# A change to a kernel

A Trainium2 kernel in raw Bass. Each change is traced through the code before it is run; then its result is given, and at the end why.

## The inputs

From the reference program:

~~~python
kernel_name = 'mk_sandwich_d1_jaxref_r4_c14b80'
_drawn_inputs = setup_inputs
def setup_inputs(seed: int=0):
    np.random.seed(seed)
    _w = jnp.asarray
    def _L0_attn_setup():
        import jax, jax.numpy as jnp
        import numpy as np
        D_MODEL = 256
        N_HEADS = 16
        HEAD_DIM = D_MODEL // N_HEADS
        MAX_LEN = 512
        BATCH = 2
        SEQ = 512
        key = jax.random.key(seed)
        ks = jax.random.split(key, 10)
        s = 1.0 / np.sqrt(D_MODEL)
        inp = {'x': jax.random.normal(ks[0], (BATCH, SEQ, D_MODEL), dtype=jnp.float32), 'Wq': jax.random.uniform(ks[1], (D_MODEL, D_MODEL), jnp.float32, -s, s), 'bq': jax.random.uniform(ks[2], (D_MODEL,), jnp.float32, -s, s), 'Wk': jax.random.uniform(ks[3], (D_MODEL, D_MODEL), jnp.float32, -s, s), 'bk': jax.random.uniform(ks[4], (D_MODEL,), jnp.float32, -s, s), 'Wv': jax.random.uniform(ks[5], (D_MODEL, D_MODEL), jnp.float32, -s, s), 'bv': jax.random.uniform(ks[6], (D_MODEL,), jnp.float32, -s, s), 'Wo': jax.random.uniform(ks[7], (D_MODEL, D_MODEL), jnp.float32, -s, s), 'bo': jax.random.uniform(ks[8], (D_MODEL,), jnp.float32, -s, s), 'rel_emb': jax.random.normal(ks[9], (MAX_LEN * 2 - 1, HEAD_DIM), dtype=jnp.float32)}
        return inp
    _L0_attn_in = _L0_attn_setup()
    def _L0_ffn_setup():
        import jax, jax.numpy as jnp
        import numpy as np
        B, S, D = (8, 1024, 256)
        E, R, K = (6, 16, 2)
        key = jax.random.key(seed)
        ks = jax.random.split(key, 9)
        sc = 0.02
        return {'x': jax.random.normal(ks[0], (B, S, D), jnp.float32), 'base_W': jax.random.normal(ks[1], (D, D), jnp.float32) * sc, 'base_b': jax.random.normal(ks[2], (D,), jnp.float32) * sc, 'shared_A': jax.random.normal(ks[3], (R, D), jnp.float32) * sc, 'shared_B': jax.random.normal(ks[4], (D, R), jnp.float32) * sc, 'routed_A': jax.random.normal(ks[5], (E, R, D), jnp.float32) * sc, 'routed_B': jax.random.normal(ks[6], (E, D, R), jnp.float32) * sc, 'router_W': jax.random.normal(ks[7], (E, D), jnp.float32) * sc, 'router_b': jax.random.normal(ks[8], (E,), jnp.float32) * sc}
    _L0_ffn_in = _L0_ffn_setup()
    _d = {'L0_attn_x': _L0_attn_in['x'], 'L0_attn_Wq': _L0_attn_in['Wq'], 'L0_attn_bq': _L0_attn_in['bq'], 'L0_attn_Wk': _L0_attn_in['Wk'], 'L0_attn_bk': _L0_attn_in['bk'], 'L0_attn_Wv': _L0_attn_in['Wv'], 'L0_attn_bv': _L0_attn_in['bv'], 'L0_attn_Wo': _L0_attn_in['Wo'], 'L0_attn_bo': _L0_attn_in['bo'], 'L0_attn_rel_emb': _L0_attn_in['rel_emb'], 'L0_ffn_base_W': _L0_ffn_in['base_W'], 'L0_ffn_base_b': _L0_ffn_in['base_b'], 'L0_ffn_shared_A': _L0_ffn_in['shared_A'], 'L0_ffn_shared_B': _L0_ffn_in['shared_B'], 'L0_ffn_routed_A': _L0_ffn_in['routed_A'], 'L0_ffn_routed_B': _L0_ffn_in['routed_B'], 'L0_ffn_router_W': _L0_ffn_in['router_W'], 'L0_ffn_router_b': _L0_ffn_in['router_b']}
    _x0 = _d['L0_attn_x']
    _d['L0_attn_x'] = jax.random.normal(jax.random.fold_in(jax.random.key(seed), 1), (16, 1024, 256), dtype=_x0.dtype)
    del _x0
    return _d
def setup_inputs(seed=0):
    import zlib
    import numpy as np
    out = dict(_drawn_inputs(seed))
    spreads = {}
    factors = {}
    for name, (base, spread) in spreads.items():
        noise = np.random.default_rng([zlib.crc32(name.encode()), seed]).standard_normal(out[name].shape)
        drawn = base * np.exp(spread * noise) if base else spread * noise
        out[name] = jnp.asarray(drawn.astype(out[name].dtype))
    for name, factor in factors.items():
        out[name] = (out[name] * factor).astype(out[name].dtype)
    return out
~~~

## The kernel

This version passes the check below. Parts that the changes do not touch are left out, as marked.

~~~python
from contextlib import ExitStack
import numpy as np
import concourse.bass as bass
from concourse import mybir
B, L, D = 16, 1024, 256
H, HD = 16, 16
MAX_LEN = 512
NREL = 2 * MAX_LEN - 1
E, R = 6, 16
P = 128
NT = B * L // P
TPB = L // P
JC = L // P
NJP = JC // 2
IW = 32
NI = P // IW
NG = NJP * NI
ROWS = 96
SPLIT = (0, 0, 1)
SPLIT_ST = (0, 1, 0)
TWC = 3 * P
OCT = 8
RP = 3
# ... lines 24 to 26 left out
NU = 2 * L
NA = R + E * R
NH = NA + E
EPS = 1e-5
# ... lines 31 to 34 left out
def sandwich_kernel(nc, x, wqT, bq, wkT, bk, wvT, bv, woT, bo, relT, baseT, base_b,
                    shAT, shBT, roAT, roBT, rtT, rtb, out):
    f32, f16 = mybir.dt.float32, mybir.dt.float16
    ALU = mybir.AluOpType
    ACT = mybir.ActivationFunctionType
# ... lines 40 to 46 stand in the diff
        def sb(name, shape, dt=f32):
            return ctx.enter_context(nc.sbuf_tensor(name, shape, dt))
        def sem(name):
            return ctx.enter_context(nc.semaphore(name))
        ident = sb("ident", [P, P])
        ident16 = sb("ident16", [P, P], f16)
# ... lines 53 to 55 left out
        mhalf = sb("mhalf", [P, 1])
        eps = sb("eps", [P, 1])
        one = sb("one", [P, 1])
        w_q = sb("w_q", [P, 2, D])
        w_k = sb("w_k", [P, 2, D])
        w_v = sb("w_v", [P, 2, D])
        w_o = sb("w_o", [P, 2, D])
        w_base = sb("w_base", [P, 2, D])
        w_a = sb("w_a", [P, 2, NH])
        w_b = sb("w_b", [NA, D])
        w_q2 = sb("w_q2", [P, 2, 2, D], f16)
        w_k2 = sb("w_k2", [P, 2, 2, D], f16)
        w_v2 = sb("w_v2", [P, 2, 2, D], f16)
        w_o2 = sb("w_o2", [P, 2, 2, D], f16)
        w_base2 = sb("w_base2", [P, 2, 2, D], f16)
        w_a2 = sb("w_a2", [P, 2, 2, NH], f16)
        w_b2 = sb("w_b2", [NA, 2, D], f16)
        b_qk = sb("b_qk", [P, 4])
        b_v = sb("b_v", [P, D])
        b_o = sb("b_o", [P, D])
        b_base = sb("b_base", [P, D])
        b_rt = sb("b_rt", [P, E])
        relf = sb("relf", [HD, NREL])
        tf = sb("tf", [HD, NU + OCT - 1])
        th = sb("th", [HD, NU + OCT - 1], f16)
        tl = sb("tl", [HD, NU + OCT - 1], f16)
        tw = sb("tw", [P, RP, NJP, TWC], f16)
        ks = sb("ks", [ROWS, H // 2, L], f16)
        vs = sb("vs", [P, JC, H, 32])
        raw = sb("raw", [P, RP, H, P], f16)
        qm = sb("qm", [ROWS, 2, H, P], f16)
        rm = sb("rm", [P, NI, IW // OCT, RN * H], f16)
        prob = sb("prob", [P, 2, 2, H, P])
# ... lines 89 to 98 left out
        osum = sb("osum", [P, H, 17])
        rden = sb("rden", [P, H])
# ... lines 101 to 106 stand in the diff
        xT2 = sb("xT2", [P, 2, 2, P], f16)
        st0 = sb("st0", [P, 6])
        mv0 = sb("mv0", [P, 2])
        ve0 = sb("ve0", [P, 1])
        rs0 = sb("rs0", [P, 1])
        qkf = sb("qkf", [P, 4, P])
        qkb = sb("qkb", [P, 4, P])
        qkh = sb("qkh", [P, 4, P], f16)
        qkl = sb("qkl", [P, 4, P], f16)
        vf = sb("vf", [P, D])
        vpad = sb("vpad", [P, H, 32])
# ... lines 118 to 121 left out
        x1 = sb("x1", [P, D])
# ... lines 123 to 125 left out
        x1T2 = sb("x1T2", [P, 2, 2, P], f16)
        st1 = sb("st1", [P, 6])
        mv1 = sb("mv1", [P, 2])
        ve1 = sb("ve1", [P, 1])
        rs1 = sb("rs1", [P, 1])
        st2 = sb("st2", [P, 6])
        mv2 = sb("mv2", [P, 2])
        ve2 = sb("ve2", [P, 1])
        rs2 = sb("rs2", [P, 1])
        st3 = sb("st3", [P, 6])
        mv3 = sb("mv3", [P, 2])
# ... lines 137 to 158 left out
        y2 = sb("y2", [P, D])
        y2n = sb("y2n", [P, D])
        res = sb("res", [P, D])
        sc = ctx.enter_context(nc.psum_tensor("sc", [P, 6, 512], f32))
        pw = ctx.enter_context(nc.psum_tensor("pw", [P, 512], f32))
# ... lines 164 to 167 left out
        s_const = sem("s_const")
        s_cpool = sem("s_cpool")
        s_cdve = sem("s_cdve")
        s_tsplit = sem("s_tsplit")
        s_tst = sem("s_tst")
        s_tws = sem("s_tws")
        s_tw = [sem(f"s_tw{j}") for j in range(NJP)]
        s_ks = [sem(f"s_ks{j}") for j in range(NJP)]
        s_vs = [sem(f"s_vs{j}") for j in range(NJP)]
        s_raw = sem("s_raw")
        s_qm = sem("s_qm")
# ... lines 179 to 200 left out
        s_mv1 = sem("s_mv1")
# ... lines 202 to 204 left out
        s_mv2 = sem("s_mv2")
# ... lines 206 to 219 left out
        s_mv3 = sem("s_mv3")
# ... lines 221 to 223 left out
        s_x = sem("s_x")
        s_mv0 = sem("s_mv0")
        s_rs0 = sem("s_rs0")
        s_xn = sem("s_xn")
        s_xTp = sem("s_xTp")
        s_xT = sem("s_xT")
        s_qkp = sem("s_qkp")
        s_qkf = sem("s_qkf")
        s_qks = sem("s_qks")
        s_qkst = sem("s_qkst")
        s_vp = sem("s_vp")
        s_vf = sem("s_vf")
        s_v = sem("s_v")
        s_vst = sem("s_vst")
        s_nmr = sem("s_nmr")
        s_oT2 = sem("s_oT2")
        s_xT2 = sem("s_xT2")
        s_x1T2 = sem("s_x1T2")
        s_hT2 = sem("s_hT2")
        s_y = sem("s_y")
        s_yn = sem("s_yn")
# ... lines 245 to 259 stand in the diff
                for k in range(UNROLL):
                    tile(t + k, t + (k + TPB), att=True, proj=True, a=True, b=True, ph=2 + k)
# ... lines 262 to 264 left out
        def _(sp):
            def const(dst, src):
                sp.dma_start(dst, src).then_inc(s_const, 16)
# ... lines 268 to 307 stand in the diff
                                 if isinstance(it, int) else src[:, :, bass.ds(it * P, P)]).then_inc(s_raw, 16)
            def load_queries(b, it):
                for s in range(2):
                    for k, part in enumerate(SPLIT):
                        r = (3 * s + k) * HD
                        src = qk_s[part, 0, b].rearrange("(h s d) t -> s d h t", s=2, d=HD)
                        dst = qm[r:r + HD, it % 2, :, :].rearrange("p (h s) t -> p s h t", s=2)
                        sp.dma_start(dst[:, s, :, :], src[s, :, :, it * P:it * P + P]).then_inc(s_qm, 16)
            def load_keys(b, jp):
                for s in range(2):
                    for k, part in enumerate(SPLIT_ST):
                        r = (3 * s + k) * HD
                        src = qk_s[part, 1, b].rearrange("(h s d) t -> s d h t", s=2, d=HD)
                        j = 2 * P * jp
                        sp.dma_start(ks[r:r + HD, :, j:j + 2 * P], src[s, :, :, j:j + 2 * P])\
                          .then_inc(s_ks[jp], 16)
# ... lines 324 to 328 left out
            def after(sem, value):
                sp.wait_ge(sem, value)
                sp.sem_inc(s_step, 1)
            def tile(b, it, att, proj, a, bb, new=False, last=False, end=False, wrap=False, first=False):
# ... lines 333 to 357 left out
                if att and not end:
                    nit = 0 if last else it + 1
                    after(s_scores, t * NG + NI)
                    load_window(nit, 0)
# ... lines 362 to 368 stand in the diff
                if last and not end:
                    after(s_pv, t * NJP + 1)
                    load_values(b + 1, 0)
                if att and not end:
                    after(s_scores, t * NG + 2 * NI)
                    load_window(nit, 1)
# ... lines 375 to 381 stand in the diff
                            sp.dma_start(dst[:, :, it * P:it * P + P] if isinstance(it, int)
                                         else dst[:, :, bass.ds(it * P, P)],
                                         src[:, 2 * sel:2 * sel + 2, :]).then_inc(s_qkst, 16)
# ... lines 385 to 387 left out
                if att and not end:
                    after(s_scores, t * NG + 3 * NI)
                    load_window(nit, 2)
# ... lines 391 to 397 stand in the diff
                    after(s_pv, t * NJP + 3)
                    load_values(b + 1, 2)
                if bb:
                    after(s_res, t - 1)
# ... lines 402 to 417 stand in the diff
                load_keys(0, jp)
                load_values(0, jp)
# ... lines 420 to 433 left out
            batch(B - 2, turn=True)
            batch(B - 1, wrap=True, end=True)
# ... lines 436 to 442 stand in the diff
        def _(pool):
# ... lines 444 to 468 stand in the diff
                                base=-h0, pattern=[[-1, half_h], [0, P]], channel_multiplier=1)
                pool.drain()
# ... lines 471 to 479 left out
            def mask(i):
                for s, ((q, n), c) in enumerate(zip(RUNS, RCOL)):
                    src = raw[:, s, :, i * IW:(i + 1) * IW].rearrange("p h (m e) -> p m h e", e=OCT)
                    last = g.tensor_tensor(rm[:, i, :, c * H:(c + n) * H].rearrange("p m (h e) -> p m h e", e=n),
                                           src[:, :, :, q:q + n],
                                           mask_r[:, c:c + n].rearrange("p (a b e) -> p a b e", a=1, b=1)
                                           .to_broadcast((P, IW // OCT, H, n)), ALU.mult)
                last.then_inc(s_mask, 1)
# ... lines 488 to 491 left out
            def split(two, whole, inc):
                g.tensor_tensor(two[0], whole, ones_like(whole), ALU.mult)
                pool.drain()
                g.tensor_tensor(two[1], whole, two[0], ALU.subtract).then_inc(inc, 1)
            def ones_like(x):
                return one[0:x.shape[0], :].to_broadcast(tuple(x.shape))
            def flat(x):
# ... lines 499 to 508 stand in the diff
                    pool.wait_ge(s_x1T, t - 1)
# ... lines 510 to 518 stand in the diff
                    pool.wait_ge(s_part, t * NJP)
                    g.tensor_tensor(wp[:, :, :, :].rearrange("p j h d -> p (j h) d"),
                                    parts[:, :, :, :].rearrange("p j h d -> p (j h) d"),
                                    wst[:, :, :].rearrange("p j (h a) -> p (j h) a", a=1)
                                    .to_broadcast((P, NJP * H, 17)), ALU.mult).then_inc(s_wp, 1)
                    pool.drain()
# ... lines 525 to 527 left out
                    g.tensor_tensor(o2, wf[:, 0:n2], wf[:, n2:2 * n2], ALU.add)
                    pool.drain()
# ... lines 530 to 536 stand in the diff
                    pool.wait_ge(s_qkst, n * 64)
                    split([flat(qkh[:, :, :]), flat(qkl[:, :, :])], flat(qkb[:, :, :]), s_qks)
                if a:
                    pool.wait_ge(s_oT, t)
# ... lines 541 to 547 stand in the diff
                    pool.wait_ge(s_hT, t - 1)
                    split([hT2[:, 0, :], hT2[:, 1, :]], hT[:, :], s_hT2)
                if a:
                    pool.wait_ge(s_y0, t)
                    g.tensor_tensor(y[:, :], y0[:, :], b_o[:, :], ALU.add).then_inc(s_y, 1)
                if b:
                    pool.wait_ge(s_y20, t - 1)
                    g.tensor_tensor(y2[:, :], y20[:, :], b_base[:, :], ALU.add).then_inc(s_y2, 1)
# ... lines 556 to 569 left out
                if a:
                    pool.wait_ge(s_mv2, t)
                    rstd(rs2, mv2, ve2).then_inc(s_rs2, 1)
                if att:
                    for i in range(1, NI - 1):
                        pool.wait_ge(s_scores, t * NG + NG - NI + i + 1)
                        mask(i)
                if b:
# ... lines 578 to 592 stand in the diff
                out3 = bank.rearrange("p (h i) -> p h i", i=IW)
                j = (2 * jp + c) * P
                for h in range(H // 2):
                    last = mm(bank[:, 2 * h * IW:(2 * h + 2) * IW], ks[:, h, j:j + P],
                              qm[:, qb, 2 * h:2 * h + 2, i * IW:(i + 1) * IW],
                              start=(h == 0), stop=False, skip_group_check=True)
                for m in range(IW // OCT):
                    u = P - 1 - (i * IW + OCT * m) + c * P
                    for s, ((q, n), r) in enumerate(zip(RUNS, RCOL)):
                        last = mm(out3[:, :, OCT * m + q:OCT * m + q + n], tw[:, s, jp, u:u + P],
# ... lines 603 to 631 left out
            def transpose2(dst, src):
                for c in range(2):
                    last = nc.tensor.transpose(dst[:, c * P:(c + 1) * P], src[:, c * P:(c + 1) * P],
                                               ident[:, :])
                return last
            def product(dst, *pairs):
                steps = [(lhs(i), rhs(j)) for lhs, rhs in pairs for i, j in ((0, 0), (0, 1), (1, 0))]
                for m, (lhs, rhs) in enumerate(steps):
                    last = mm(dst, lhs, rhs, start=(m == 0), stop=(m == len(steps) - 1))
                return last
            def both(lhs, rhs, cols=slice(None)):
                return [(lambda i, c=c: lhs[:, i, c, cols], lambda j, c=c: rhs[:, j, c, :]) for c in range(2)]
# ... lines 644 to 675 left out
            def wide(t, n, g, att, proj, a):
                jp, k = divmod(g, NI)
                if k and (a if jp == 0 else att):
                    pj = (jp - 1) % NJP
                    if k == 1:
# ... lines 681 to 687 stand in the diff
                    elif k == 2:
                        pv(pj, 1).then_inc(s_pv, 1)
                    else:
                        transpose_parts(t * NJP + jp - 1)
                if k == 0 and jp < 3 and proj:
# ... lines 693 to 711 stand in the diff
                for g in range(NG):
                    jp, k = divmod(g, NI)
                    old = a if g == 0 else att
                    if att:
                        if k == 0:
                            pe.wait_ge(s_tw[jp], t * 16 + 16)
                            pe.wait_ge(s_ks[jp], batch_of(t) * 96 + 96)
                        if g == 0:
                            pe.wait_ge(s_qm, t * 96 + 96)
                        if jp == 0:
                            pe.wait_ge(s_mask, t * NI + k + 1)
                        free = t * NG + g - NBUF + 1
                        if not (isinstance(free, int) and free <= 0):
                            pe.wait_ge(s_exp, free)
                        scores(g, 0, buffer(ph, g), ph % 2)
                    if read is not None:
                        pe.wait_ge(*read)
                    if old:
                        transpose_max(t * NG + g)
                    if att:
                        scores(g, 1, buffer(ph, g), ph % 2).then_inc(s_scores, 1)
                    wide_first = k == 1 or g in (0, 8)
                    if wide_first:
                        wide(t, n, g, att, proj, a)
                    if old:
                        pe.wait_ge(s_nmr, t * NG + g)
                    read = mixed(t, g, att, a, b)
                    if not wide_first:
# ... lines 740 to 753 stand in the diff
                if not (isinstance(free, int) and free <= 0):
# ... lines 755 to 761 left out
            def tile(t, n, att, proj, a, b, ph=None):
                for g in range(NG):
# ... lines 764 to 790 left out
                    if g == 5 and b:
                        act.wait_ge(s_lg, t - 1)
                        A(eg[:, :], lg[:, :], ACT.Exp, bias=nlm[:, 0:1], accum_out=gsum[:, :]).then_inc(s_eg, 1)
                    if k == 2 and old:
                        act.wait_ge(s_pv, stage + 1)
                        copy(ot[:, :, :].rearrange("p c i -> p (c i)"), pw[:, :]).then_inc(s_ot, 1)
                    if k == 3 and old:
                        act.wait_ge(s_ott, stage + 1)
                        if jp == 1 and a:
                            act.wait_ge(s_wp, t)
# ... lines 801 to 815 stand in the diff
                        copy(oT[:, :, :].rearrange("p c i -> p (c i)"), p_t).then_inc(s_oT, 1)
# ... lines 817 to 819 left out
        @block.vector
# ... lines 821 to 855 stand in the diff
                v.tensor_reduce(r1[:, 0:2 * H], sc[:, 2 * buf:2 * buf + 2, :].rearrange("p c (h i) -> p (c h) i", i=IW),
                                axis=AX.X, op=ALU.max, apply_transpose=True).then_inc(s_rmax, 1)
            def spread(g, count):
                jp, i = divmod(g, NI)
                dve.wait_ge(s_maxT, count)
                part = nm[0:H, jp % 2, i * IW:(i + 1) * IW]
# ... lines 862 to 864 left out
                v.tensor_tensor(nmm[0:H, :, :], part.rearrange("h (a i) -> h a i", a=1)
                                .to_broadcast((H, 2, IW)), mask_h[:, :, :], ALU.mult).then_inc(s_nm, 1)
            def side(g, t, n, proj, a, b):
                if g == 1 and a:
                    dve.wait_ge(s_nmt, t * NJP)
                    v.tensor_reduce(nmin[:, :], nmt[:, :, :].rearrange("p j h -> p h j"), axis=AX.X,
                                    op=ALU.min)
                    dve.drain()
# ... lines 873 to 883 stand in the diff
                    v.tensor_tensor(lg[:, :], hf[:, NA:NH], b_rt[:, :], ALU.add)
                    dve.drain()
                    v.tensor_reduce(nlm[:, :], lg[:, :], axis=AX.X, op=ALU.max, negate=True).then_inc(s_lg, 1)
                if g == 5 and b:
                    dve.wait_ge(s_eg, t - 1)
                    v.reciprocal(rg[:, :], gsum[:, :])
                    dve.drain()
# ... lines 891 to 913 left out
                if g == 9 and b:
                    dve.drain()
                    v.reciprocal(rss[:, :], ssume[:, :])
                    dve.drain()
                    v.tensor_scalar(swn[:, :], sw[:, :], rss[:, 0:1], None, ALU.mult)
                    dve.drain()
                    v.tensor_tensor(hw[:, R:NA].rearrange("p (e r) -> p e r", r=R),
                                    hf[:, R:NA].rearrange("p (e r) -> p e r", r=R),
                                    swn[:, :].rearrange("p (e a) -> p e a", a=1).to_broadcast((P, E, R)),
# ... lines 923 to 938 stand in the diff
                if g == 15 and a:
                    dve.wait_ge(s_rs2, t)
                    normal(xn1[:, :], x1[:, :], mv2, rs2).then_inc(s_xn1, 1)
            def tile(t, n, att, proj, a, b, ph=None):
                for g in range(NG):
                    if a if g == 0 else att:
                        spread((g - 1) % NG, t * NG + g)
                    if att:
                        maxima(buffer(ph, g), t * NG + g + 1)
                    side(g, t, n, proj, a, b)
# ... lines 949 to 977 left out
~~~

## The check

Each version is built for the chip and then run in the instruction-level simulator with its race detector on. The run must end, and the outputs must be finite and agree with the reference within bounds. A version can fail by a data race, a semaphore race, a deadlock, NaN or inf, wrong values, a read of memory that it has not written, or a refusal by the build. The simulator fills memory that was never written with NaN and refuses most reads of bytes that still belong to an earlier tile. The race detector takes semaphore waits and drains, with what follows from them, as order. Queue order serves between TensorE's matmuls and transposes, except in the row-tile case below; on another engine it does not order a compute instruction's write after an earlier compute instruction's read, whatever the distance. It also counts as data races, when nothing orders them, two engines on one PSUM bank and 32-partition quadrant, reads included; two matmuls from different row tiles of one tiling mode into one bank and quadrant; and two Pool instructions in which different Q7 cores both read or both write the same 16 partitions, the cores being counted from each operand's start partition. A wait on an engine's compute instruction covers its earlier compute instructions. Most reads of SBUF or PSUM bytes last written under another tensor's name are refused, padding included.

## Change 1, to the kernel above

~~~diff
--- before.py
+++ after.py
@@ -40,7 +40,7 @@
     AX = mybir.AxisListType
     qk_s = nc.dram_tensor("qk_s", (2, 2, B + 1, D, L), f16, kind="Internal").ap()
     v_s = nc.dram_tensor("v_s", ((B + 1) * TPB, P, H * 32), f32, kind="Internal").ap()
-    t_s = nc.dram_tensor("t_s", (2, HD, NU + OCT - 1), f16, kind="Internal").ap()
+    t_s = nc.dram_tensor("t_s", (3, HD, NU + OCT - 1), f16, kind="Internal").ap()
     tw_s = nc.dram_tensor("tw_s", (RP, P, NU), f16, kind="Internal").ap()
     ctx = ExitStack()
     with ctx:
@@ -101,6 +101,14 @@
         o = sb("o", [P, H, HD])
         oT = sb("oT", [P, 2, P])
         oT2 = sb("oT2", [P, 2, 2, P], f16)
+        x_all = prob[:, 0, 0, :, :].rearrange("p h i -> p (h i)")
+        xp = [x_all[:, k * D:(k + 1) * D] for k in range(TPB)]
+        stp = sb("stp", [P, TPB, 6])
+        mvp = sb("mvp", [P, TPB, 2])
+        vep = sb("vep", [P, TPB])
+        rsp = sb("rsp", [P, TPB])
+        qkh1 = sb("qkh1", [P, 4, P], f16)
+        qkl1 = sb("qkl1", [P, 4, P], f16)
         xin = sb("xin", [P, D])
         xn = sb("xn", [P, D])
         xT = sb("xT", [P, 2, P])
@@ -245,15 +253,32 @@
         s_y2 = sem("s_y2")
         s_y2n = sem("s_y2n")
         s_step = sem("s_step")
-        N_CONST = 20 * 16
+        s_const2 = sem("s_const2")
+        s_rel = sem("s_rel")
+        s_x0 = sem("s_x0")
+        s_cid = sem("s_cid")
+        s_mvp = sem("s_mvp")
+        s_rsp = sem("s_rsp")
+        s_wk = sem("s_wk")
+        s_whi = sem("s_whi")
+        s_xnp = sem("s_xnp")
+        s_tp = sem("s_tp")
+        s_xsp = sem("s_xsp")
+        s_qkpp = sem("s_qkpp")
+        s_qkbp = sem("s_qkbp")
+        s_qksp = sem("s_qksp")
+        s_vpp = sem("s_vpp")
+        s_vvp = sem("s_vvp")
+        N_CONST = 8 * 16
+        N_CONST2 = 12 * 16
+        first_T = [xT2, x1T2]
+        first_h = [qkh, qkh1]
+        first_l = [qkl, qkl1]
         block = ctx.enter_context(nc.Block())
         def batch_of(t):
             return t // TPB
         assert (NT - 2) % UNROLL == 0
         def passes(eng, tile):
-            tile(-TPB, 0, att=False, proj=True, a=False, b=False)
-            with eng.Fori(1, TPB) as n:
-                tile(n - TPB, n, att=False, proj=True, a=False, b=False)
             tile(0, TPB, att=True, proj=True, a=False, b=False, ph=0)
             tile(1, TPB + 1, att=True, proj=True, a=True, b=False, ph=1)
             with nc.Fori(2, NT, UNROLL, engines=(eng.engine,), hint_back_edge=True) as t:
@@ -268,40 +293,33 @@
             def two(a):
                 return a.rearrange("(c p) n -> p c n", p=P)
             sp.sem_inc(s_out, 16)
-            const(relf[:, :], relT)
-            for dst, src in ((w_q, wqT), (w_k, wkT), (w_v, wvT), (w_o, woT), (w_base, baseT)):
+            sp.dma_start(x_all[:, 0:2 * D].rearrange("p (c d) -> p c d", d=D),
+                         x[0:2 * P, :].rearrange("(c p) d -> p c d", p=P)).then_inc(s_x0, 16)
+            for dst, src in ((w_q, wqT), (w_k, wkT), (w_v, wvT)):
                 const(dst[:, :, :], two(src))
-            const(w_a[:, :, 0:R], two(shAT))
-            const(w_a[:, :, R:NA], two(roAT))
-            const(w_a[:, :, NA:NH], two(rtT))
-            const(w_b[0:R, :], shBT)
-            const(w_b[R:NA, :], roBT)
             for c in range(2):
                 const(b_qk[:, c:c + 1], bq[c * P:(c + 1) * P].rearrange("(p a) -> p a", a=1))
                 const(b_qk[:, 2 + c:3 + c], bk[c * P:(c + 1) * P].rearrange("(p a) -> p a", a=1))
-            for dst, src in ((b_v, bv), (b_o, bo), (b_base, base_b), (b_rt, rtb)):
-                const(dst[:, :], src.rearrange("(a n) -> a n", a=1).to_broadcast((P, src.shape[0])))
-            const(xin[:, :], x[0:P, :])
-            assert N_CONST == 16 * 20
+            const(b_v[:, :], bv.rearrange("(a n) -> a n", a=1).to_broadcast((P, D)))
+            assert N_CONST == 16 * 8
+            sp.wait_ge(s_tsplit, 1)
+            sp.dma_start(t_s[0], th[:, :]).then_inc(s_tst, 16)
+            sp.dma_start(t_s[2], th[:, :]).then_inc(s_tst, 16)
+            sp.wait_ge(s_tsplit, 2)
+            sp.dma_start(t_s[1], tl[:, :]).then_inc(s_tst, 16)
+            sp.wait_ge(s_tst, 48)
+            for q in range(OCT):
+                sp.dma_start(tw_s.rearrange("s p u -> (s p) u")[3 * HD * q:3 * HD * (q + 1), :],
+                             t_s.rearrange("k d u -> (k d) u")[:, OCT - 1 - q:OCT - 1 - q + NU]).then_inc(s_tws, 16)
             sp.wait_ge(s_xn, 1)
-            sp.dma_start(xin[:, :], x[P:2 * P, :]).then_inc(s_x, 16)
-            sp.wait_ge(s_tsplit, 2)
-            sp.dma_start(t_s[0], th[:, :]).then_inc(s_tst, 16)
-            sp.dma_start(t_s[1], tl[:, :]).then_inc(s_tst, 16)
-            sp.wait_ge(s_tst, 32)
-            for k in range(RP * OCT):
-                q, part = divmod(k, 3)
-                r = k % OCT * HD
-                sp.dma_start(tw_s[k // OCT, r:r + HD, :],
-                             t_s[SPLIT_ST[part], :, OCT - 1 - q:OCT - 1 - q + NU]).then_inc(s_tws, 16)
-            sp.wait_ge(s_tws, RP * OCT * 16)
+            sp.dma_start(xin[:, :], x[(TPB + 1) * P:(TPB + 2) * P, :]).then_inc(s_x, 16)
             def load_window(it, jp):
                 u = (TPB - 1) * P - it * P + 2 * P * jp
                 src = tw_s.rearrange("s p u -> p s u")
                 sp.dma_start(tw[:, :, jp, :], src[:, :, bass.ds(u, TWC)] if not isinstance(u, int)
                              else src[:, :, u:u + TWC]).then_inc(s_tw[jp], 16)
-            def load_raw(b, it):
-                for k in range(RP * OCT):
+            def load_raw(b, it, some=range(RP * OCT)):
+                for k in some:
                     r = k % OCT * HD
                     src = qk_s[SPLIT[k % 3], 0, b].rearrange("(h d) t -> d h t", d=HD)
                     sp.dma_start(raw[r:r + HD, k // OCT, :, :], src[:, :, it * P:it * P + P]
@@ -362,7 +380,7 @@
                     if last:
                         load_keys(b + 1, 0)
                 if proj:
-                    after(s_xn, n + 2)
+                    after(s_xn, t + 2)
                     row = it * P if wrap else (n + 2) * P
                     sp.dma_start(xin[:, :], x[row:row + P, :] if isinstance(row, int)
                                  else x[bass.ds(row, P), :]).then_inc(s_x, 16)
@@ -375,7 +393,7 @@
                     if last:
                         load_keys(b + 1, 1)
                 if proj:
-                    after(s_qks, n + 1)
+                    after(s_qks, t + 1)
                     for part, src in ((0, qkh), (1, qkl)):
                         for sel in range(2):
                             dst = qk_s[part, sel, b + 1].rearrange("(c p) t -> p c t", p=P)
@@ -391,7 +409,7 @@
                     if last:
                         load_keys(b + 1, 2)
                 if proj:
-                    after(s_v, n + 1)
+                    after(s_v, t + 1)
                     dst = v_s[n] if isinstance(n, int) else v_s[bass.ds(n, 1)].rearrange("a p f -> (a p) f")
                     sp.dma_start(dst, vpad[:, :, :].rearrange("p h d -> p (h d)")).then_inc(s_vst, 16)
                 if last and not end:
@@ -402,16 +420,27 @@
                     row = (t - 2) * P
                     sp.dma_start(out[row:row + P, :] if isinstance(row, int)
                                  else out[bass.ds(row, P), :], res[:, :]).then_inc(s_out, 16)
-            tile(-1, 0, False, True, False, False)
-            with sp.Fori(1, TPB) as it:
-                tile(-1, it, False, True, False, False)
-            for jp in range(NJP):
-                load_window(0, jp)
+            def first_stores(k):
+                if k:
+                    sp.wait_ge(s_qkst, k * 64)
+                sp.wait_ge(s_qksp, k + 1)
+                for part, src in ((0, first_h[k % 2]), (1, first_l[k % 2])):
+                    for sel in range(2):
+                        sp.dma_start(qk_s[part, sel, 0].rearrange("(c p) t -> p c t", p=P)[:, :, k * P:(k + 1) * P],
+                                     src[:, 2 * sel:2 * sel + 2, :]).then_inc(s_qkst, 16)
+                sp.wait_ge(s_vvp, k + 1)
+                sp.dma_start(v_s[k], vpad[:, :, :].rearrange("p h d -> p (h d)")).then_inc(s_vst, 16)
+            first_stores(0)
+            for k in range(1, TPB):
+                first_stores(k)
+                if k < 7:
+                    load_raw(0, 0, range(4 * k - 4, 4 * k))
+                if k == 1:
+                    sp.wait_ge(s_tws, OCT * 16)
+                if k < 5:
+                    load_window(0, k - 1)
+            sp.wait_ge(s_qm, 96)
             sp.wait_ge(s_qkst, TPB * 64)
-            sp.wait_ge(s_cpool, 1)
-            load_queries(0, 0)
-            load_raw(0, 0)
-            load_keys(0, 0)
             sp.wait_ge(s_vst, TPB * 16)
             load_values(0, 0)
             for jp in range(1, NJP):
@@ -436,7 +465,7 @@
             tile(B, 0, False, False, True, True)
             tile(B, 1, False, False, False, True)
             sp.wait_ge(s_out, NT * 16 + 16)
-            sp.wait_ge(s_x, (NT + TPB + 1) * 16)
+            sp.wait_ge(s_x, (NT + 1) * 16)
             sp.wait_ge(s_qkst, (NT + TPB) * 64)
             sp.wait_ge(s_vst, (NT + TPB) * 16)
         @block.gpsimd
@@ -444,25 +473,36 @@
             g = nc.gpsimd
             g.memset(ident[:, :], 1.0)
             g.memset(ident16[:, :], 1.0)
+            g.memset(mhalf[:, :], -0.5)
+            g.memset(eps[:, :], EPS)
+            g.memset(one[:, :], 1.0)
+            g.memset(vpad[:, :, :], 1.0)
+            pool.drain()
+            def keep(v, op, base, pattern, mult):
+                g.affine_select(out=v, in_=v, compare_op=op, fill=0.0, base=base, pattern=pattern,
+                                channel_multiplier=mult)
+            keep(ident[:, :], ALU.is_equal, 0, [[-1, P]], 1)
+            keep(ident16[:, :], ALU.is_equal, 0, [[-1, P]], 1)
+            pool.drain().then_inc(s_cid, 1)
+            def first_rstd(a, b):
+                v8 = lambda t: t[:, :].rearrange("p (k a) -> p k a", a=1)[:, a:b, :]
+                g.tensor_tensor(v8(vep), mvp[:, a:b, 1:2],
+                                eps[:, :].rearrange("p (k a) -> p k a", a=1).to_broadcast((P, b - a, 1)), ALU.add)
+                pool.drain()
+                g.tensor_tensor(v8(rsp), v8(vep), mhalf[:, :].rearrange("p (k a) -> p k a", a=1)
+                                .to_broadcast((P, b - a, 1)), ALU.pow).then_inc(s_rsp, 1)
+            pool.wait_ge(s_mvp, 2)
+            first_rstd(0, 2)
             g.memset(pick[:, :, :], 0.0)
             g.memset(mask_h[:, :, :], 1.0)
             g.memset(qm[:, :, :, :], 0.0)
             g.memset(mask_r[:, :], 1.0)
             g.memset(gate[:, :], -1.0)
             g.memset(best[:, :], -2.0)
-            g.memset(mhalf[:, :], -0.5)
-            g.memset(eps[:, :], EPS)
-            g.memset(one[:, :], 1.0)
-            g.memset(vpad[:, :, :], 1.0)
             g.memset(nmm[:, :, :], 0.0)
             g.memset(nm[:, :, :], 0.0)
             g.memset(r1[:, :], 0.0)
             pool.drain()
-            def keep(v, op, base, pattern, mult):
-                g.affine_select(out=v, in_=v, compare_op=op, fill=0.0, base=base, pattern=pattern,
-                                channel_multiplier=mult)
-            keep(ident[:, :], ALU.is_equal, 0, [[-1, P]], 1)
-            keep(ident16[:, :], ALU.is_equal, 0, [[-1, P]], 1)
             half_h = H // 2
             for h0 in (0, half_h):
                 g.affine_select(out=pick[:, :, :], in_=pick[:, :, :], compare_op=ALU.not_equal, fill=1.0,
@@ -499,10 +539,6 @@
                 return x.rearrange("p c i -> p (c i)")
             def tile(t, n, att, proj, a, b, ph=None):
                 if att:
-                    if isinstance(t, int) and t == 0:
-                        pool.wait_ge(s_raw, RP * OCT * 16)
-                        for i in range(NI - 1):
-                            mask(i)
                     pool.wait_ge(s_scores, t * NG)
                     mask(NI - 1)
                 if b:
@@ -510,9 +546,9 @@
                     split([flat(x1T2[:, k, :, :]) for k in range(2)], flat(x1T[:, :, :]), s_x1T2)
                     g.tensor_copy(x1b[:, :], x1[:, :])
                 if proj:
-                    pool.wait_ge(s_xT, n + 1)
+                    pool.wait_ge(s_xT, t + 1)
                     split([flat(xT2[:, k, :, :]) for k in range(2)], flat(xT[:, :, :]), s_xT2)
-                    pool.wait_ge(s_mv0, n + 2)
+                    pool.wait_ge(s_mv0, t + 2)
                     rstd(rs0, mv0, ve0).then_inc(s_rs0, 1)
                 if a:
                     pool.wait_ge(s_wst, t)
@@ -530,7 +566,7 @@
                     g.tensor_tensor(osum[:, :, :].rearrange("p h d -> p (h d)"), o2[:, 0:n2 // 2],
                                     o2[:, n2 // 2:n2], ALU.add).then_inc(s_osum, 1)
                 if proj:
-                    pool.wait_ge(s_qkf, n + 1)
+                    pool.wait_ge(s_qkf, t + 1)
                     g.tensor_tensor(qkb[:, :, :], qkf[:, :, :],
                                     b_qk[:, :].rearrange("p (e a) -> p e a", a=1).to_broadcast((P, 4, P)), ALU.add)
                     pool.drain()
@@ -541,7 +577,7 @@
                     split([flat(oT2[:, k, :, :]) for k in range(2)], flat(oT[:, :, :]), s_oT2)
                 if proj:
                     pool.wait_ge(s_vst, n * 16)
-                    pool.wait_ge(s_vf, n + 1)
+                    pool.wait_ge(s_vf, t + 1)
                     g.tensor_tensor(vpad[:, :, 0:HD], vf[:, :].rearrange("p (h d) -> p h d", d=HD),
                                     b_v[:, :].rearrange("p (h d) -> p h d", d=HD), ALU.add).then_inc(s_v, 1)
                 if b:
@@ -578,15 +614,23 @@
                     pool.wait_ge(s_y2n, t - 1)
                     pool.wait_ge(s_out, (t - 1) * 16)
                     g.tensor_tensor(res[:, :], y2n[:, :], x1b[:, :], ALU.add).then_inc(s_res, 1)
+            pool.wait_ge(s_mvp, TPB)
+            first_rstd(2, TPB)
             pool.wait_ge(s_mv0, 1)
             rstd(rs0, mv0, ve0).then_inc(s_rs0, 1)
+            for k in range(TPB):
+                if k == TPB - 1:
+                    pool.wait_ge(s_raw, RP * OCT * 16)
+                    for i in range(NI - 1):
+                        mask(i)
+                pool.wait_ge(s_qkbp, k + 1)
+                if k > 1:
+                    pool.wait_ge(s_qkst, (k - 1) * 64)
+                split([flat(first_h[k % 2][:, :, :]), flat(first_l[k % 2][:, :, :])], flat(qkb[:, :, :]), s_qksp)
             passes(pool, tile)
         @block.tensor
         def _(pe):
             mm = nc.tensor.matmul
-            pe.wait_ge(s_const, N_CONST)
-            pe.wait_ge(s_cpool, 1)
-            pe.wait_ge(s_cdve, 1)
             def scores(g, c, buf, qb):
                 jp, i = divmod(g, NI)
                 bank = sc[:, 2 * buf + c, :]
@@ -681,7 +725,7 @@
                         pe.wait_ge(s_exp, t * NG + g - 1)
                         pe.wait_ge(s_vs[pj], batch_of(t - 1 if jp == 0 else t) * 16 + 16)
                         if proj and jp < 3:
-                            pe.wait_ge((s_xT, s_qkf, s_vf)[jp], n + 1)
+                            pe.wait_ge((s_xT, s_qkf, s_vf)[jp], t + 1)
                         else:
                             pe.wait_ge(s_part, t * NJP + jp - 1)
                         pv(pj, 0)
@@ -693,19 +737,19 @@
                     if a if jp == 0 else att:
                         pe.wait_ge(s_part, t * NJP + jp - 1)
                     elif jp == 0:
-                        pe.wait_ge(s_vf, n)
+                        pe.wait_ge(s_vf, t)
                     if jp == 0:
-                        pe.wait_ge(s_xn, n + 1)
+                        pe.wait_ge(s_xn, t + 1)
                         transpose2(pw[:, 0:2 * P], xn).then_inc(s_xTp, 1)
                     elif jp == 1:
-                        pe.wait_ge(s_xT2, n + 1)
+                        pe.wait_ge(s_xT2, t + 1)
                         for m, w in enumerate((w_q2, w_k2)):
                             for e in range(2):
                                 last = product(pw[:, (2 * m + e) * P:(2 * m + e + 1) * P],
                                                *both(w, xT2, slice(e * P, (e + 1) * P)))
                         last.then_inc(s_qkp, 1)
                     else:
-                        pe.wait_ge(s_qkf, n + 1)
+                        pe.wait_ge(s_qkf, t + 1)
                         product(pw[:, 0:D], *both(xT2, w_v2)).then_inc(s_vp, 1)
             def tile(t, n, att, proj, a, b, ph=None):
                 read = None
@@ -740,14 +784,99 @@
                         wide(t, n, g, att, proj, a)
                     if old:
                         shift(buffer(ph, g - 1), t * NG + g)
+            def first_transpose(k):
+                if k > 1:
+                    pe.wait_ge(s_xsp, k - 1)
+                pe.wait_ge(s_xnp, k + 1)
+                transpose2(sc[:, k % 2, 0:2 * P], xp[k]).then_inc(s_tp, 1)
+            def first_products(k):
+                x2 = first_T[k % 2]
+                pe.wait_ge(s_xsp, k + 1)
+                if k > 1:
+                    pe.wait_ge(s_qkbp, k - 1)
+                for m, w in enumerate((w_q2, w_k2)):
+                    for e in range(2):
+                        last = product(sc[:, 2 + k % 2, (2 * m + e) * P:(2 * m + e + 1) * P],
+                                       *both(w, x2, slice(e * P, (e + 1) * P)))
+                last.then_inc(s_qkpp, 1)
+                if k > 1:
+                    pe.wait_ge(s_vvp, k - 1)
+                product(sc[:, 4 + k % 2, 0:D], *both(x2, w_v2)).then_inc(s_vpp, 1)
+            pe.wait_ge(s_cid, 1)
+            first_transpose(0)
+            first_transpose(1)
+            pe.wait_ge(s_cdve, 1)
+            first_products(0)
+            first_products(1)
+            first_transpose(2)
+            first_transpose(3)
+            for k in range(2, TPB):
+                first_products(k)
+                if k + 2 < TPB:
+                    first_transpose(k + 2)
+            pe.wait_ge(s_cpool, 1)
+            pe.wait_ge(s_cdve, 2)
+            pe.wait_ge(s_vvp, TPB)
             passes(pe, tile)
         @block.scalar
         def _(act):
             A = nc.scalar.activation
-            act.wait_ge(s_const, N_CONST)
-            act.wait_ge(s_cdve, 1)
             def copy(dst, src):
                 return A(dst, src, ACT.Copy)
+            def const2(dst, src):
+                act.dma_start(dst, src).then_inc(s_const2, 16)
+            def two(a):
+                return a.rearrange("(c p) n -> p c n", p=P)
+            act.dma_start(relf[:, :], relT).then_inc(s_rel, 16)
+            const2(x_all[:, 2 * D:TPB * D].rearrange("p (c d) -> p c d", d=D),
+                   x[2 * P:TPB * P, :].rearrange("(c p) d -> p c d", p=P))
+            const2(xin[:, :], x[TPB * P:(TPB + 1) * P, :])
+            const2(w_o[:, :, :], two(woT))
+            const2(w_base[:, :, :], two(baseT))
+            const2(w_a[:, :, 0:R], two(shAT))
+            const2(w_a[:, :, R:NA], two(roAT))
+            const2(w_a[:, :, NA:NH], two(rtT))
+            const2(w_b[0:R, :], shBT)
+            const2(w_b[R:NA, :], roBT)
+            for dst, src in ((b_o, bo), (b_base, base_b), (b_rt, rtb)):
+                const2(dst[:, :], src.rearrange("(a n) -> a n", a=1).to_broadcast((P, src.shape[0])))
+            assert N_CONST2 == 16 * 12
+            act.wait_ge(s_const, N_CONST)
+            copy(w_q2[:, 0, :, :], w_q[:, :, :]).then_inc(s_whi, 1)
+            copy(w_v2[:, 0, :, :], w_v[:, :, :]).then_inc(s_whi, 1)
+            act.wait_ge(s_wk, 1)
+            copy(w_k2[:, 0, :, :], w_k[:, :, :]).then_inc(s_whi, 1)
+            act.wait_ge(s_const2, N_CONST2)
+            for w, w2 in ((w_o, w_o2), (w_base, w_base2), (w_a, w_a2)):
+                copy(w2[:, 0, :, :], w[:, :, :]).then_inc(s_whi, 1)
+            copy(w_b2[:, 0, :], w_b[:, :]).then_inc(s_whi, 1)
+            def first_queries():
+                act.wait_ge(s_cpool, 1)
+                act.wait_ge(s_qkst, 64)
+                for s in range(2):
+                    for k in range(3):
+                        r = (3 * s + k) * HD
+                        src = qk_s[SPLIT[k], 0, 0].rearrange("(h s d) t -> s d h t", s=2, d=HD)
+                        dst = qm[r:r + HD, 0, :, :].rearrange("p (h s) t -> p s h t", s=2)
+                        act.dma_start(dst[:, s, :, :], src[s, :, :, 0:P]).then_inc(s_qm, 16)
+            def first_keys():
+                act.wait_ge(s_qkst, 128)
+                for s in range(2):
+                    for k in range(3):
+                        r = (3 * s + k) * HD
+                        src = qk_s[SPLIT_ST[k], 1, 0].rearrange("(h s d) t -> s d h t", s=2, d=HD)
+                        act.dma_start(ks[r:r + HD, :, 0:2 * P], src[s, :, :, 0:2 * P]).then_inc(s_ks[0], 16)
+            for k in range(TPB):
+                act.wait_ge(s_qkpp, k + 1)
+                if k:
+                    act.wait_ge(s_qksp, k)
+                for e in range(4):
+                    last = A(qkb[:, e, :], sc[:, 2 + k % 2, e * P:(e + 1) * P], ACT.Identity, bias=b_qk[:, e:e + 1])
+                last.then_inc(s_qkbp, 1)
+                if k == 2:
+                    first_queries()
+                if k == 4:
+                    first_keys()
             def exp(g, buf, count, free):
                 jp, i = divmod(g, NI)
                 act.wait_ge(s_shift, count)
@@ -801,15 +930,15 @@
                         copy(parts[:, pj, :, :],
                              pw[:, :].rearrange("p (h d) -> p h d", d=32)[:, :, 0:17]).then_inc(s_part, 1)
                     if g == 0 and proj:
-                        act.wait_ge(s_xTp, n + 1)
+                        act.wait_ge(s_xTp, t + 1)
                         copy(xT[:, :, :].rearrange("p c i -> p (c i)"), pw[:, 0:2 * P]).then_inc(s_xT, 1)
                     if g == 4 and proj:
-                        act.wait_ge(s_qkp, n + 1)
-                        act.wait_ge(s_qks, n)
+                        act.wait_ge(s_qkp, t + 1)
+                        act.wait_ge(s_qks, t)
                         copy(qkf[:, :, :].rearrange("p e i -> p (e i)"), pw[:, :]).then_inc(s_qkf, 1)
                     if g == 8 and proj:
-                        act.wait_ge(s_vp, n + 1)
-                        act.wait_ge(s_v, n)
+                        act.wait_ge(s_vp, t + 1)
+                        act.wait_ge(s_v, t)
                         copy(vf[:, :], pw[:, 0:D]).then_inc(s_vf, 1)
                     if g == 8 and a:
                         act.wait_ge(s_oTp, t)
@@ -821,35 +950,77 @@
         def _(dve):
             v = nc.vector
             def stats(st, mv, src):
-                v.bn_stats(st[:, :], src)
+                v.bn_stats(st, src)
                 dve.drain()
-                return v.bn_aggr(mv[:, :], st[:, :])
+                return v.bn_aggr(mv, st)
             def normal(dst, src, mv, rs):
                 return v.tensor_scalar(dst, src, mv[:, 0:1], rs[:, 0:1], ALU.subtract, ALU.mult)
-            dve.wait_ge(s_const, N_CONST)
-            stats(st0, mv0, xin[:, :]).then_inc(s_mv0, 1)
-            v.tensor_scalar(w_k[:, :, :], w_k[:, :, :], HD ** -0.5, None, ALU.mult)
-            v.tensor_scalar(b_qk[:, 2:4], b_qk[:, 2:4], HD ** -0.5, None, ALU.mult)
-            dve.drain()
-            weights = ((w_q, w_q2), (w_k, w_k2), (w_v, w_v2), (w_o, w_o2), (w_base, w_base2), (w_a, w_a2))
-            for w, w2 in weights:
-                v.tensor_copy(w2[:, 0, :, :], w[:, :, :])
-            v.tensor_copy(w_b2[:, 0, :], w_b[:, :])
-            dve.drain()
-            for w, w2 in weights:
-                v.tensor_tensor(w2[:, 1, :, :], w[:, :, :], w2[:, 0, :, :], ALU.subtract)
-            v.tensor_tensor(w_b2[:, 1, :], w_b[:, :], w_b2[:, 0, :], ALU.subtract).then_inc(s_cdve, 1)
-            dve.wait_ge(s_rs0, 1)
-            normal(xn[:, :], xin[:, :], mv0, rs0).then_inc(s_xn, 1)
+            def first_stats(k):
+                stats(stp[:, k, :], mvp[:, k, :], xp[k]).then_inc(s_mvp, 1)
+            def first_normal(k):
+                v.tensor_scalar(xp[k], xp[k], mvp[:, k, 0:1], rsp[:, k:k + 1], ALU.subtract, ALU.mult).then_inc(s_xnp, 1)
+            def first_split(k):
+                x2 = first_T[k % 2]
+                src = sc[:, k % 2, 0:2 * P].rearrange("p (c i) -> p c i", i=P)
+                if k > 1:
+                    dve.wait_ge(s_vpp, k - 1)
+                dve.wait_ge(s_tp, k + 1)
+                v.tensor_copy(x2[:, 0, :, :], src)
+                dve.drain()
+                v.tensor_tensor(x2[:, 1, :, :], src, x2[:, 0, :, :], ALU.subtract).then_inc(s_xsp, 1)
+            def first_values(k):
+                if k:
+                    dve.wait_ge(s_vst, k * 16)
+                dve.wait_ge(s_vpp, k + 1)
+                v.tensor_tensor(vpad[:, :, 0:HD], sc[:, 4 + k % 2, 0:D].rearrange("p (h d) -> p h d", d=HD),
+                                b_v[:, :].rearrange("p (h d) -> p h d", d=HD), ALU.add).then_inc(s_vvp, 1)
+            def low(w, w2, whi):
+                dve.wait_ge(s_whi, whi)
+                return v.tensor_tensor(w2[:, 1, :, :], w[:, :, :], w2[:, 0, :, :], ALU.subtract)
+            dve.wait_ge(s_x0, 16)
+            first_stats(0)
+            first_stats(1)
             v.memset(tf[:, 0:OCT - 1], 0.0)
+            dve.wait_ge(s_rel, 16)
             v.tensor_copy(tf[:, OCT - 1:OCT - 1 + MAX_LEN], relf[:, NREL - MAX_LEN:NREL])
             v.tensor_copy(tf[:, OCT - 1 + MAX_LEN:OCT - 1 + MAX_LEN + NREL], relf[:, :])
             v.tensor_copy(tf[:, OCT - 1 + MAX_LEN + NREL:NU + OCT - 1],
                           relf[:, NREL - 1:NREL].to_broadcast((HD, NU - MAX_LEN - NREL)))
             dve.drain()
             v.tensor_copy(th[:, :], tf[:, :]).then_inc(s_tsplit, 1)
+            dve.wait_ge(s_const, N_CONST)
+            v.tensor_scalar(w_k[:, :, :], w_k[:, :, :], HD ** -0.5, None, ALU.mult)
+            v.tensor_scalar(b_qk[:, 2:4], b_qk[:, 2:4], HD ** -0.5, None, ALU.mult).then_inc(s_wk, 1)
+            dve.wait_ge(s_rsp, 1)
+            first_normal(0)
+            first_normal(1)
+            v.tensor_tensor(tl[:, :], tf[:, :], th[:, :], ALU.subtract).then_inc(s_tsplit, 1)
+            low(w_q, w_q2, 1)
+            low(w_v, w_v2, 2)
             dve.drain()
-            v.tensor_tensor(tl[:, :], tf[:, :], th[:, :], ALU.subtract).then_inc(s_tsplit, 1)
+            low(w_k, w_k2, 3).then_inc(s_cdve, 1)
+            first_split(0)
+            first_split(1)
+            dve.wait_ge(s_const2, N_CONST2)
+            for k in range(2, TPB):
+                first_stats(k)
+            stats(st0[:, :], mv0[:, :], xin[:, :]).then_inc(s_mv0, 1)
+            dve.wait_ge(s_rsp, 2)
+            first_normal(2)
+            first_normal(3)
+            first_values(0)
+            for k in range(2, TPB):
+                first_split(k)
+                first_values(k - 1)
+                if k + 2 < TPB:
+                    first_normal(k + 2)
+                if k in (3, 4, 5):
+                    low(*((w_o, w_o2), (w_base, w_base2), (w_a, w_a2))[k - 3], k + 1)
+            dve.wait_ge(s_whi, 7)
+            v.tensor_tensor(w_b2[:, 1, :], w_b[:, :], w_b2[:, 0, :], ALU.subtract).then_inc(s_cdve, 1)
+            dve.wait_ge(s_rs0, 1)
+            normal(xn[:, :], xin[:, :], mv0, rs0).then_inc(s_xn, 1)
+            first_values(TPB - 1)
             dve.wait_ge(s_cpool, 1)
             def maxima(buf, count):
                 dve.wait_ge(s_scores, count)
@@ -873,11 +1044,11 @@
                     v.tensor_tensor(dm[:, :, :], nmin[:, :].rearrange("p (a h) -> p a h", a=1)
                                     .to_broadcast((P, NJP, H)), nmt[:, :, :], ALU.subtract).then_inc(s_dm, 1)
                 if g == 2 and proj:
-                    dve.wait_ge(s_x, (n + 1) * 16)
-                    stats(st0, mv0, xin[:, :]).then_inc(s_mv0, 1)
+                    dve.wait_ge(s_x, (t + 1) * 16)
+                    stats(st0[:, :], mv0[:, :], xin[:, :]).then_inc(s_mv0, 1)
                 if g == 3 and proj:
-                    dve.wait_ge(s_rs0, n + 2)
-                    dve.wait_ge(s_xTp, n + 1)
+                    dve.wait_ge(s_rs0, t + 2)
+                    dve.wait_ge(s_xTp, t + 1)
                     normal(xn[:, :], xin[:, :], mv0, rs0).then_inc(s_xn, 1)
                 if g == 4 and b:
                     dve.wait_ge(s_hf, t - 1)
@@ -923,16 +1094,16 @@
                                     ALU.mult).then_inc(s_hw, 1)
                 if g == 12 and a:
                     dve.wait_ge(s_y, t)
-                    stats(st1, mv1, y[:, :]).then_inc(s_mv1, 1)
+                    stats(st1[:, :], mv1[:, :], y[:, :]).then_inc(s_mv1, 1)
                 if g == 13 and b:
                     dve.wait_ge(s_y2, t - 1)
-                    stats(st3, mv3, y2[:, :]).then_inc(s_mv3, 1)
+                    stats(st3[:, :], mv3[:, :], y2[:, :]).then_inc(s_mv3, 1)
                 if g == 13 and a:
                     dve.wait_ge(s_rs1, t)
                     normal(yn[:, :], y[:, :], mv1, rs1).then_inc(s_yn, 1)
                 if g == 14 and a:
                     dve.wait_ge(s_x1, t)
-                    stats(st2, mv2, x1[:, :]).then_inc(s_mv2, 1)
+                    stats(st2[:, :], mv2[:, :], x1[:, :]).then_inc(s_mv2, 1)
                 if g == 14 and b:
                     dve.wait_ge(s_rs3, t - 1)
                     normal(y2n[:, :], y2[:, :], mv3, rs3).then_inc(s_y2n, 1)
~~~

### Trace

1. Hunks in order.
   - `t_s` grows to three planes.
   - `xp` becomes eight 256-column slices of `prob[:, 0, 0]`. New tensors are `stp`, `mvp`, `vep`, `rsp`, `qkh1` and `qkl1`.
   - Sixteen semaphores are added, `N_CONST` is 128 and `N_CONST2` is 192, and the projection-only passes leave `passes`.
   - SP: constants are reduced, the `t_s`/`tw_s` stores are rewritten, the `xin` load is moved, and `load_raw` takes a range.
   - SP tile: `n+…` becomes `t+…`. `first_stores` replaces the first tiles, and the final `s_x` count changes.
   - Pool: identities come first, then `first_rstd`, a prelude of splits, and `t`-based counts.
   - PE: `first_transpose` uses `sc` banks 0/1, and `first_products` uses banks 2/3 and 4/5.
   - ACT: second constants, high weight halves, biased evacuations, and first query and key loads.
   - DVE: `first_stats`, `first_normal`, `first_split`, `first_values`, `low`, and reordered table work.

2. Constant counts. SP issues `w_q`, `w_k`, `w_v` (3), four `b_qk` columns and `b_v`: 8 × 16 = 128. ACT issues `x_all` tail, `xin`, `w_o`, `w_base`, three parts of `w_a`, two of `w_b` and three biases: 12 × 16 = 192. Both agree with the asserts. `x_all` has 16·128 = 2048 columns = 8·256, so `xp[7]` ends at 2048. The first two slices come under `s_x0`, the others under `s_const2`, all under the name `prob`.

3. Does the new `tw_s` store keep the layout? Formerly row block k used q = k // 3 and part = k % 3, with planes (0, 1, 0). Now block q covers rows 48q to 48q+47 and takes planes 0, 1, 2, where plane 2 is a second copy of `th`. For q = 7 the rows end at 384 = 3·128. The columns start at `OCT - 1 - q` as before. The three stores raise `s_tst` to 48 before the reads, and eight copies raise `s_tws` to 128, which SP awaits before the first window. The layout holds.

4. PSUM in the prelude. `first_transpose(2)` rewrites bank 0 after `s_xsp` ≥ 1, DVE's finished reads of tile 0. `first_products(2)` rewrites bank 2 after `s_qkbp` ≥ 1 and bank 4 after `s_vvp` ≥ 1. `first_split(2)` rewrites `xT2` after `s_vpp` ≥ 1, which covers tile 0's products. Each DVE instruction has at most one PSUM tensor input. No bank conflict appears here.

5. Weights. DVE scales `w_k` and `b_qk`, and the second operation raises `s_wk`; a wait on it covers the first. ACT writes `w_k2`'s high half after that wait. ACT's `w_q2` and `w_v2` copies come under counts 1 and 2, and `low` waits for them. `s_cdve` reaches 1 on the third `low`, covering the others. PE waits for it before tile 0's products.

6. Does `tl` read `th` without a drain? `v.tensor_copy(th, tf)` is now followed by two scalings, `dve.wait_ge(s_rsp, 1)`, two normals, and the `tl` subtraction. The intervening waits do not await the `th` copy. The check's stated rule denies order to a write after an earlier read; this is a read after an earlier write. The Trainium skill's Vector engine page says a same-engine read-after-write is unsafe without a semaphore, but measured that one intervening Vector operation removed the stale read; here there are four. It stays a possible race, not a certain one.

7. SP's path after the table stores, in program order:
   `sp.wait_ge(s_xn, 1)`
   `sp.dma_start(xin[:, :], x[(TPB + 1) * P:(TPB + 2) * P, :]).then_inc(s_x, 16)`
   then function definitions, then `first_stores(0)`. SP cannot issue any first store of keys, queries or values until `s_xn` is 1. Who raises it? `first_normal` raises `s_xnp`, not `s_xn`. The printed increments of `s_xn` are the `normal(xn[:, :], xin[:, :], mv0, rs0)` after DVE's prelude loop, and the later one in `side` at g = 3.

8. Can DVE reach that normal without SP's first stores? By hand: after the table work and `first_split(0)`, `first_split(1)`, DVE takes the stats of tiles 2 to 7 and of `xin`, raising `s_mvp` to 8 and `s_mv0` to 1. It waits for `s_rsp` ≥ 2, which Pool's `first_rstd(2, TPB)` supplies. `first_normal(2)` and `first_normal(3)` follow. `first_values(0)` has no store wait and raises `s_vvp` to 1.
   In the loop at k = 2, `first_split(2)` needs `s_vpp` ≥ 1 and `s_tp` ≥ 3, both reachable. Then `first_values(1)` executes `dve.wait_ge(s_vst, k * 16)` with k = 1, so it needs `s_vst` ≥ 16.

9. Who raises `s_vst`? `first_stores(k)` does, with `sp.dma_start(v_s[k], vpad…).then_inc(s_vst, 16)`, and so does the projection branch of SP's `tile`, which comes later still. SP is held at `s_xn` ≥ 1 before either. DVE is held at `s_vst` ≥ 16 before the `normal` that gives `s_xn` its first count. Each waits for the other.

10. Could another engine break the cycle? Pool's `rstd(rs0, mv0, ve0)` supplies `s_rs0` early, but that only feeds the DVE instruction after the loop. Pool's prelude splits tiles 0 and 1, then at k = 2 waits `s_qkst` ≥ 64, also from SP's `first_stores`. ACT at k = 2 needs `s_qksp` ≥ 2, which Pool can give, then `first_queries` waits `s_qkst` ≥ 64. PE runs on to `first_products(3)` at most, where `s_vvp` ≥ 2 is missing. None of these writes `s_xn` or `s_vst`. SP's only printed initial credit is `sp.sem_inc(s_out, 16)`, so nothing primes the pair.

11. Did the old order have the same shape? In the removed prelude DVE made its first `xn` directly after the constants, with no `s_vst` wait ahead of it, so SP's early wait could be met. The new prelude pushes that `normal` behind all but the last value store, yet the SP wait kept its place ahead of `first_stores`. The cycle belongs to the change.

12. Remaining places. In `first_stores`, k = 1 to 6 load raw blocks 0–3 up to 20–23, all 24; each follows `s_qkst` ≥ 64, so tile 0 is in DRAM. Windows 0 to 3 go out at k = 1 to 4. ACT's query loads wait 64 and its key loads wait 128, covering tile 0 and tiles 0–1. The renumbering is consistent: SP's `tile` with t = 0 and n = `TPB` waits `s_xn` ≥ 2 before loading row block 10. None of this is reached.

13. Ranking. The cycle SP (`s_xn` ≥ 1) → DVE (`s_vst` ≥ 16) → SP is met on every schedule, in the second `first_values`. The undrained `th` read comes earlier but is only a possible race, with several operations between. The forecast is that the run stops with SP, DVE, Pool, ACT and PE all waiting.

Verdict before the run: it deadlocks (chance of passing: 2 in 100).

### Result

The version failed with a data race.

~~~text
RaceCondition: Single-core race (core 0)
READ(th) without proper synchronization with prior op WRITE(th) which is DVE instruction #9, but this READ is only synchronized with DVE instructions through #8.
Prior Instruction I-15608 : DVE TensorCopy out=[dt.float16@th_set:[[2055, 16], [1, 2055]]] in=[dt.float32@tf_set:[[2055, 16], [1, 2055]]]  update:S[s_tsplit]++1
Current Instruction I-15615 : DVE TensorTensor out=[dt.float16@tl_set:[[2055, 16], [1, 2055]]] in=[dt.float32@tf_set:[[2055, 16], [1, 2055]], dt.float16@th_set:[[2055, 16], [1, 2055]]] op=AluOpType.subtract  update:S[s_tsplit]++1
~~~

## Trying a fix

Step 6 found it: I-15608 (#9) writes `th`, I-15615 reads it, and order reaches only #8. A `dve.drain()` before `tl` orders them. Steps 7 to 9's cycle is mended too, and PE gains the missing `s_qkbp` wait for ACT's last bank 3 read.

~~~diff
--- before.py
+++ after.py
@@ -312,6 +312,4 @@
                 sp.dma_start(tw_s.rearrange("s p u -> (s p) u")[3 * HD * q:3 * HD * (q + 1), :],
                              t_s.rearrange("k d u -> (k d) u")[:, OCT - 1 - q:OCT - 1 - q + NU]).then_inc(s_tws, 16)
-            sp.wait_ge(s_xn, 1)
-            sp.dma_start(xin[:, :], x[(TPB + 1) * P:(TPB + 2) * P, :]).then_inc(s_x, 16)
             def load_window(it, jp):
                 u = (TPB - 1) * P - it * P + 2 * P * jp
@@ -440,4 +438,6 @@
                 if k < 5:
                     load_window(0, k - 1)
+            sp.wait_ge(s_xn, 1)
+            sp.dma_start(xin[:, :], x[(TPB + 1) * P:(TPB + 2) * P, :]).then_inc(s_x, 16)
             sp.wait_ge(s_qm, 96)
             sp.wait_ge(s_qkst, TPB * 64)
@@ -818,4 +818,5 @@
             pe.wait_ge(s_cdve, 2)
             pe.wait_ge(s_vvp, TPB)
+            pe.wait_ge(s_qkbp, TPB)
             passes(pe, tile)
         @block.scalar
@@ -995,4 +996,5 @@
             first_normal(0)
             first_normal(1)
+            dve.drain()
             v.tensor_tensor(tl[:, :], tf[:, :], th[:, :], ALU.subtract).then_inc(s_tsplit, 1)
             low(w_q, w_q2, 1)
~~~

The drain completes the `th` copy before `tl` reads it. SP now stores all first tiles before awaiting `s_xn`; DVE needs only the store of tile 5 to reach that normal, so the cycle opens. `s_x` keeps its total. ACT raises `s_qkbp` to 8 without needing PE's passes, so the added wait cannot close a cycle. The buffer numbering and several loads are left out, so another hidden race remains the main risk. Chance of passing: 80 in 100.

The patched version passed the check.

The run confirms the four edits together: the `th` race is gone and the run ends. The patched version was not run on a chip. The drain cures the race without undoing the prelude. Moving SP's wait and load opens the printed cycle. No run tests either move or PE's `s_qkbp` wait alone, and the need for that wait rests on the left-out `buffer`.

## Why change 1 failed

Between instructions of the Vector engine the check counts only waits and drains, with what follows from them, as order. The starting kernel had a `dve.drain()` between copy and subtraction; the change moved the subtraction ahead of it.

On a chip this pair would probably read correctly: the Trainium skill's Vector engine page says queue order does not make such a read safe, yet one intervening Vector operation removed staleness in its measurements. That is no guarantee for this pair, not run there.

The trace in hindsight. Step 6 found the exact pair and then demoted it: "It stays a possible race, not a certain one." It weighed a chip measurement about one intervening operation against a checker that counts only waits and drains. It also dwelt on the write-after-read sentence, although the check's general statement of what counts as order already decided a read after a write.

Step 13 itself noted that the `th` read comes earlier, yet it forecast the cycle; the subtraction executes before DVE can reach `first_values(1)`, so the race is reported first. The cycle of steps 7 to 11 holds on the printed code, but no run shows that hang. Step 11 overstates what DVE's `normal` waits for: the last store wait ahead of it, in `first_values(6)`, needs the value stores of tiles 0 to 5, so all but the last two. Step 10 gives only an upper bound for PE, which would already stop in `first_transpose(4)`: that needs `s_xnp` ≥ 5, because DVE's `first_normal(4)` comes after `first_values(1)`.

The patched version also makes PE wait for `s_qkbp` at `TPB` before `passes`, so that ACT's last read of `sc` bank 3 is over. Step 4 looked only at rewrites inside the prelude and missed this hand-over; how soon PE rewrites that bank depends on the left-out `buffer`.

To carry over. When instructions of an engine other than TensorE are reordered around a drain, check each write and later read, and each read and later write, of the same bytes for a drain or a wait that still orders them. For a checker that counts only those as order, intervening operations give none, whatever a chip measurement suggests.
